# A change to a kernel

A Trainium2 kernel in raw Bass. Each change is traced through the code before it is run; then its result is given, and at the end why.

## The inputs

From the reference program:

~~~python
kernel_name = 'mk_flamingo_gated_d1_seqx_r2_5f55a1'
~~~

The reference program's inputs, by name, type and shape:

~~~text
x: float32 [8, 512, 512]
ctx_1024: float32 [8, 512, 512]
g_xattn: float32 [1]
g_ffn: float32 [1]
L0_xattn_wqg: float32 [512]
L0_xattn_bqg: float32 [512]
L0_xattn_wkg: float32 [512]
L0_xattn_bkg: float32 [512]
L0_xattn_wvg: float32 [512]
L0_xattn_bvg: float32 [512]
L0_xattn_wql: float32 [512]
L0_xattn_bql: float32 [512]
L0_xattn_wkl: float32 [512]
L0_xattn_bkl: float32 [512]
L0_xattn_wvl: float32 [512]
L0_xattn_bvl: float32 [512]
L0_xattn_wp: float32 [512]
L0_xattn_bp: float32 [512]
L0_ffn_w1: float32 [2048, 512]
L0_ffn_b1: float32 [2048]
L0_ffn_w2: float32 [512, 2048]
L0_ffn_b2: float32 [512]
~~~

## The kernel

This version passes the check below. Parts that the changes do not touch are left out, as marked.

~~~python
from contextlib import ExitStack
import concourse.bass as bass
from concourse import mybir
P = 128
F32 = mybir.dt.float32
BF16 = mybir.dt.bfloat16
F16 = mybir.dt.float16
I16 = mybir.dt.int16
ALU = mybir.AluOpType
ACT = mybir.ActivationFunctionType
AX = mybir.AxisListType
EPS = 1e-5
QP = 127.0
MIN_RANGE = 1e-6
MAGIC = 12582912.0
def gated_xattn_ffn(nc, x, ctx, ctxT, gates, cols, turned, b2, rows, blocks, w1T, w2T, out):
    B, N, D = x.shape
    HID = w1T.shape[1]
    NH = D // P
    NT = N // P
    KH = HID // P
    T = B * NT
    SCALE = float(D) ** -0.5
    PIECES = 8
    PW = NH * HID // PIECES
    SLOTS = 3
    CH = 4
    CW = KH // CH * N
    SPILLED = B - SLOTS
# ... lines 30 to 33 left out
    HN = N // 2
    assert (B, N, D, HID) == (8, 512, 512, 2048)
# ... lines 36 to 40 left out
    spill = nc.dram_tensor("spilled_hidden", (SPILLED * CH, P, CW), F32, kind="Internal").ap()
    with ExitStack() as es:
        def sb(name, shape, dt):
            return es.enter_context(nc.sbuf_tensor(name, shape, dt))
        def sem(name):
            return es.enter_context(nc.semaphore(name))
        X = sb("X", [P, B, NT, D], F32)
        w1q = sb("w1q", [P, NH * HID], BF16)
        w2q = sb("w2q", [P, KH * D], F16)
        ring = sb("ring", [P, SLOTS * CH, CW], F32)
        mid = sb("mid", [P, 3072], F32)
        ident = sb("ident", [P, P], F32)
        small = sb("small", [P, 528], F32)
        taken = [0]
        def part(n):
            taken[0] += n
            assert taken[0] <= 528
            return small[:, taken[0] - n:taken[0]]
        identb = part(P // 2).bitcast(BF16)
        colv = part(9 * NH + KH)
        acol = part(65)
        st = part(NT * 6).rearrange("p (i e) -> p i e", e=6)
        mv = part(NT * 2).rearrange("p (i e) -> p i e", e=2)
        ve1, nmean1, rstd1, nmr1 = (part(NT) for _ in range(4))
        wp2, nb, Z, rZ, rw = (part(2 * NH) for _ in range(5))
        half, ve2, sums, nmean, ssq, mxd, rstd, recs = (part(T) for _ in range(8))
        b2t = small[:, 0:D]
        tg = sb("tg", [P, 2], F32)
# ... lines 69 to 74 left out
        flat = ring[:, :, :].rearrange("p c n -> p (c n)")
        place = [0]
        def cut(n):
            place[0] += n
            assert place[0] <= 2 * CH * CW
            return flat[:, place[0] - n:place[0]]
        y_first = flat[:, 0:NT * D].rearrange("p (i k d) -> p i k d", i=NT, k=NH)
# ... lines 82 to 84 left out
        cT_sb = [cut(NT * D).rearrange("p (h i n) -> p h i n", h=NH, i=NT) for _ in range(2)]
        q_sb = [cut(NT * D).rearrange("p (i h d) -> p i h d", i=NT, h=NH) for _ in range(2)]
        sq_sb = cut(NT * D).rearrange("p (i d) -> p i d", i=NT)
        E_sb = cut(2 * D).rearrange("p (j e) -> p j e", e=P)
# ... lines 89 to 91 left out
        c_sb = cut(D)
        row_vectors = sq_sb[0:1, 0:3, :].rearrange("p i d -> p (i d)")
        ones = cut(P)
        w_stage = flat[:, 2 * CH * CW:]
# ... lines 96 to 98 left out
        M_sb = [w2f[:, 2048 + 512 * m:2560 + 512 * m].rearrange("p (h e) -> p h e", h=NH) for m in range(2)]
        bvb = w2f[:, 3072:4096].rearrange("p (j r) -> p j r", r=P)
        Rh = mid[:, 0:512]
        rowc = mid[:, 512:1024]
        ksum = mid[:, 1024:1536].rearrange("p (h e) -> p h e", h=NH)
# ... lines 104 to 109 stand in the diff
        blocks_r = ring[:, :, :].bitcast(F16)
        blocks_w = mid[:, :].bitcast(F16).rearrange("p (s k n) -> p s k n", s=SLOTS, n=HN)
        w2v = w2q[:, :].rearrange("p (k n) -> p k n", k=KH)
        B11, B12, B21, B22 = (w2v[:, HK * r:HK * r + HK, HN * c:HN * c + HN] for r in range(2) for c in range(2))
        T1, T2, T3, T4 = B12, blocks_w[:, 0], blocks_w[:, 2], blocks_w[:, 1]
        hq16 = w1q[:, :].bitcast(I16).rearrange("p (c k n) -> p c k n", c=CH, n=N)
        WQ, BQ, WV, BV = \
            [[colv[:, (4 * g + c) * NH:(4 * g + c + 1) * NH] for g in range(2)] for c in range(4)]
        WP = colv[:, 8 * NH:9 * NH]
        B1 = colv[:, 9 * NH:9 * NH + KH]
        PS = es.enter_context(nc.psum_tensor("PS", [P, 8, 512], F32))
        psG = PS[:, 0:2, 0:2 * P + 4].rearrange("p a (h e) -> p a h e", h=2)[:, :, :, 0:P]
        psS = PS[:, 0:2, P:P + 2]
        psT = PS[:, 2:4, :].rearrange("p a (h e) -> p (a h) e", e=P)
        psR = PS[:, 4:6, :].rearrange("p a (h e) -> p (a h) e", e=P)
        psA = PS[0:64, 4, 0:P]
        psK = PS[0:64, 5, :]
        psC = PS[:, 7, :]
        OUT_BANK = [0, 1, 6, 7]
        def spread(bank):
            return PS[:, bank, 0:P]
        H_BANK = [0, 1, 2, 3, 6, 7]
# ... lines 132 to 138 stand in the diff
        x_in = [sem(f"x_in{b}") for b in range(B)]
        k_in = [sem(f"k_in{s}") for s in range(2)]
        cT_in = [sem(f"cT_in{s}") for s in range(2)]
        first_in = sem("first_in")
        w1_in = [sem(f"w1_in{k}") for k in range(NH)]
        w2_in = [sem(f"w2_in{n}") for n in range(2)]
        zeroed = sem("zeroed")
        ident_ready = sem("ident_ready")
# ... lines 147 to 149 left out
        setup = sem("setup")
# ... lines 151 to 153 left out
        yf_done, x0_done = sem("yf_done"), sem("x0_done")
# ... lines 155 to 161 left out
        o_done, x2_done, nm_done, sq_done, mxd_done = (sem(n) for n in
            ("o_done", "x2_done", "nm_done", "sq_done", "mxd_done"))
        early_step = sem("early_step")
        first_rz, first_rw = sem("first_rz"), sem("first_rw")
        ve_done, last_ve, rstd_done = sem("ve_done"), sem("last_ve"), sem("rstd_done")
        w1_step, w1y_done, w1q_done = (sem(n) for n in ("w1_step", "w1y_done", "w1q_done"))
# ... lines 168 to 174 stand in the diff
        hs_step, hscale = sem("hs_step"), sem("hscale")
        b2_done, xb_done, hy_done, hq_done = (sem(n) for n in ("b2_done", "xb_done", "hy_done", "hq_done"))
        hq_used = [sem(f"hq_used{c}") for c in range(CH - 1)]
        product_done = sem("product_done")
# ... lines 179 to 185 left out
        def key_tile(b, i):
            k = k_sb[b % 2][:, i]
            return bass.AP(tensor=k.tensor, offset=k.offset, ap=[k.ap[0], [PAIR, NH // 2], [P + 1, 2], [1, P]])
# ... lines 189 to 192 left out
        def wait(eng, semaphore, n):
            if n > 0:
                eng.wait_ge(semaphore, n)
        def groups(eng, body):
            for g in range(B):
                body(g, g % SLOTS, g // SLOTS, g == B - 1)
        def positions(eng, body):
            for p in range(B):
                body(p, (p + SPILLED) % B, (p + SPILLED) % SLOTS, p // SLOTS, p % 2)
        def place_of(p):
            return (p + SPILLED) % B, (p + SPILLED) % SLOTS
        def numbers(p, rows, k):
            y = ring16[:, place_of(p)[1] * CH + 2 * k:place_of(p)[1] * CH + 2 * k + 2, 0:CW]
            return y.rearrange("p c (k n) -> p c k n", n=N)[:, :, :, HN * rows:HN * rows + HN]
        def own(p, c):
            return blocks_r[:, place_of(p)[1] * CH + c, CW:2 * CW].rearrange("p (k n) -> p k n", n=HN)
# ... lines 209 to 227 left out
        def sums_of(p, n):
            if (p, n) == (B - 1, 1):
                return PS[:, 4:6, 0:HN]
            return PS[:, bank_of(p, n), :].rearrange("p (j n) -> p j n", j=2)
        def quarter_of(p, rows, cols):
            return X[:, place_of(p)[0], 2 * rows:2 * rows + 2, HN * cols:HN * cols + HN]
# ... lines 234 to 241 left out
        def _(sp):
            def load_x(b):
                sp.dma_start(X[:, b, :, :], x_v[b]).then_inc(x_in[b], 16)
            def load_k(b):
                wait(sp, ks_step, 3 * (b - 1))
                wait(sp, g_done, b - 1)
                k, c = k_flat[b % 2], ctx_v[b].rearrange("p i d -> p (i d)")
                sp.dma_start(k[:, P + 1:P + 1 + RUNS * PAIR].rearrange("p (r e) -> p r e", e=PAIR)[:, :, 0:2 * P],
                             c[:, P:P + RUNS * 2 * P].rearrange("p (r e) -> p r e", e=2 * P)).then_inc(k_in[b % 2], 16)
                sp.dma_start(keys(b, 0, 0, 0), c[:, 0:P]).then_inc(k_in[b % 2], 16)
                sp.dma_start(keys(b, NT - 1, NH // 2 - 1, 1), c[:, NT * D - P:NT * D]).then_inc(k_in[b % 2], 16)
            def load_cT(b):
                wait(sp, o_done, 4 * (b - 1))
                sp.dma_start(cT_sb[b % 2], ctxT[b]).then_inc(cT_in[b % 2], 16)
            def load_w1(k):
                sp.dma_start(w_stage.rearrange("p (k a n) -> p k a n", k=NH, n=PW)[:, k], w1_v[:, k]).then_inc(w1_in[k], 16)
            def load_w2(q):
                if q < PIECES - 1:
                    sp.wait_ge(w1q_done, q + 1)
                else:
                    sp.wait_ge(w1v_done, 1)
                sp.dma_start(w_stage[:, bass.ds(q * PW, PW)].rearrange("p (k n) -> p k n", n=D),
                             w2_v[q]).then_inc(w2_in[2 * q // PIECES], 16)
            sp.dma_start(X[:, 0, 0:2, :], x_v[0][:, 0:2, :]).then_inc(first_in, 16)
            sp.dma_start(X[:, 0, 2:4, :], x_v[0][:, 2:4, :]).then_inc(x_in[0], 16)
# ... lines 267 to 277 left out
            for b in range(2, B):
                if b + 1 < B:
                    load_k(b + 1)
                if b + 2 < B:
                    load_x(b + 2)
                load_cT(b)
                if b == 2:
# ... lines 285 to 294 stand in the diff
                        if p < PLAIN:
                            sp.wait_ge(hq_done, KH * p + (c + 1) * KH // CH)
                        elif c == 0:
                            sp.wait_ge(s2_done, count(p))
                            sp.wait_ge(s3_done, count(p))
                            sp.wait_ge(multiplied, TURN[p, 1])
                        elif c == 1:
                            sp.wait_ge(multiplied, TURN[p, 5])
                        elif c == 2:
                            sp.wait_ge(a22_done, count(p))
                            sp.wait_ge(s4_done, count(p))
                            sp.wait_ge(multiplied, TURN[p, 6])
                        else:
                            sp.wait_ge(multiplied, TURN[p, 2])
                        if p == 0 and c == 0:
                            for n in range(SLOTS):
                                sp.wait_ge(spilled[n], 16 * CH * len(range(n, SPILLED, SLOTS)) + 1)
                        sp.dma_start(ring[:, place_of(p)[1] * CH + c, :],
                                     spill[place_of(p + SLOTS)[0] * CH + c]).then_inc(back_in[place_of(p)[1]][c], 16)
                if p >= 1:
                    g = place_of(p - 1)[0]
                    if p <= PLAIN:
                        sp.wait_ge(out_done, NT * (p + 2))
                    else:
                        sp.wait_ge(added, TURN[p - 1, 4])
                    sp.wait_ge(xb_done, 2 * p)
                    sp.dma_start(out_v[g], X[:, g, :, :]).then_inc(stored, 16)
            g = place_of(B - 1)[0]
            sp.wait_ge(xb_done, 2 * B)
            sp.wait_ge(added, TURN[B - 1, 7])
            sp.dma_start(out_v[g, :, 2:4, HN:D], X[:, g, 2:4, HN:D]).then_inc(stored, 16)
            sp.wait_ge(added, TURN[B - 1, 3])
            sp.dma_start(out_v[g, :, 0:2, :], X[:, g, 0:2, :]).then_inc(stored, 16)
            for j in range(2):
                sp.wait_ge(added, TURN[B - 1, 4] + j)
                sp.dma_start(out_v[g, :, 2 + j, 0:HN], X[:, g, 2 + j, 0:HN]).then_inc(stored, 16)
# ... lines 331 to 337 stand in the diff
            nc.gpsimd.memset(sel, 0.0).then_inc(zeroed, 1)
            nc.gpsimd.memset(first_row, 0.0).then_inc(zeroed, 1)
            nc.gpsimd.memset(ones, 1.0).then_inc(ones_ready, 1)
            for s in range(2):
                nc.gpsimd.memset(k_sb[s][:, :, :, P:P + 1], 1.0).then_inc(consts, 1)
            pool.wait_ge(zeroed, 3)
            nc.gpsimd.affine_select(out=ident[:, :], in_=ident[:, :], compare_op=ALU.not_equal, fill=1.0, base=0,
                                    pattern=[[-1, P]], channel_multiplier=1).then_inc(ident_ready, 1)
# ... lines 346 to 350 left out
            def rstd_x(b):
                pool.wait_ge(aggr_done, 4 * b + 4)
                wait(pool, q_done, 4 * b)
                nc.gpsimd.tensor_scalar(ve1[:, :], mv[:, :, 1], EPS, 1.0, ALU.add, ALU.mult).then_inc(ln_step, 1)
# ... lines 355 to 359 left out
            def key_sum(b):
# ... lines 361 to 363 left out
                nc.gpsimd.tensor_tensor(total, key_tile(b, 0), key_tile(b, 1), ALU.add).then_inc(ks_step, 1)
                for i in range(2, NT):
                    pool.wait_ge(ks_step, 3 * b + i - 1)
                    nc.gpsimd.tensor_tensor(total, total, key_tile(b, i), ALU.add).then_inc(ks_step, 1)
# ... lines 368 to 370 left out
            def weighted(b):
                pool.wait_ge(rz_done, b + 1)
                nc.gpsimd.tensor_tensor(rw[:, :], rZ[:, :], wp2[:, :], ALU.mult).then_inc(rw_done, 1)
# ... lines 374 to 377 left out
            def rstd_out(b):
                if b < B - 1:
                    pool.wait_ge(sq_done, 4 * b + 4)
                    nc.gpsimd.tensor_scalar(ve2[:, 4 * b:4 * b + 4], ssq[:, 4 * b:4 * b + 4], 1.0 / D, EPS,
                                            ALU.mult, ALU.add).then_inc(ve_done, 1)
# ... lines 383 to 386 left out
                nc.gpsimd.tensor_tensor(rstd[:, 4 * b:4 * b + 4], ve2[:, 4 * b:4 * b + 4], half[:, 0:4],
                                        ALU.pow).then_inc(rstd_done, 1)
            def quantise_w1(q):
                pool.wait_ge(w1_step, 4 * NH + 4)
                w = w_stage[:, q * PW:q * PW + PW]
                nc.gpsimd.tensor_scalar(w, w, ISW1, MAGIC, ALU.mult, ALU.add).then_inc(w1y_done, 1)
                pool.wait_ge(w1y_done, q + 1)
                nc.gpsimd.tensor_scalar(w1q[:, q * PW:q * PW + PW], w, -MAGIC, 1.0, ALU.add, ALU.mult).then_inc(w1q_done, 1)
            pool.wait_ge(consts, 9)
            for b in range(-2, B + 1):
                if b + 2 < B:
                    rstd_x(b + 2)
                if b == B - 2:
# ... lines 400 to 403 left out
                    for i in range(NT):
                        nc.gpsimd.tensor_scalar(y_first[:, i].rearrange("p k d -> p (k d)"), X[:, 0, i, :],
                                                nmean[:, i:i + 1], rstd[:, i:i + 1], ALU.add, ALU.mult).then_inc(yf_done, 1)
# ... lines 407 to 420 left out
                        quantise_w1(q)
                if b == B:
                    rstd_out(b - 1)
                if 0 <= b < B - 2:
# ... lines 425 to 430 stand in the diff
                w = w_stage[:, q * CW:(q + 1) * CW]
                nc.gpsimd.tensor_scalar(w, w, ISW2, MAGIC, ALU.mult, ALU.add).then_inc(w2y_done, 1)
# ... lines 433 to 438 stand in the diff
            pool.wait_ge(weight_sums, 1)
            pool.wait_ge(h_done, KH * (B - 1))
            nc.gpsimd.tensor_tensor(T2, T3, B11, ALU.add).then_inc(weight_sums, 1)
        @block.scalar
        def _(act):
            act.dma_start(row_vectors, rows).then_inc(rows_in, 16)
            act.dma_start(colv[:, :], cols).then_inc(cols_in, 16)
            act.dma_start(tg[:, :], gates.to_broadcast([P, 2])).then_inc(gates_in, 16)
# ... lines 447 to 449 left out
            nc.scalar.activation(tg[:, :], tg[:, :], ACT.Tanh).then_inc(tanh_ready, 1)
            def squares(b, tiles):
                out = q_sb[0].rearrange("p i h d -> p i (h d)") if b == B - 1 else sq_sb
                if b < B - 1:
                    wait(act, mxd_done, b)
                if b < B - 2:
                    act.wait_ge(x2_done, 4 * b + 4)
                    nc.scalar.activation(nmean[:, 4 * b:4 * b + 4], sums[:, 4 * b:4 * b + 4], ACT.Copy,
                                         scale=-1.0 / D).then_inc(nm_done, 4)
                for i in tiles:
                    t = 4 * b + i
                    if b >= B - 2:
                        act.wait_ge(x2_done, t + 1)
                        nc.scalar.activation(nmean[:, t:t + 1], sums[:, t:t + 1], ACT.Copy,
                                             scale=-1.0 / D).then_inc(nm_done, 1)
                    act.wait_ge(nm_done, t + 1)
                    nc.scalar.activation(out[:, i, :], X[:, b, i, :], ACT.Square, bias=nmean[:, t:t + 1],
# ... lines 467 to 486 left out
            def normalise(b):
                act.wait_ge(nmr_done, b + 1)
                wait(act, g_done, b - 1)
                for i in range(NT if b > 1 else 2):
                    nc.scalar.activation(q_sb[b % 2][:, i].rearrange("p h d -> p (h d)"), X[:, b, i, :], ACT.Identity,
# ... lines 492 to 499 left out
            def quantise_last_w1():
                act.wait_ge(w1_step, 4 * NH + 4)
                w = w_stage[:, (PIECES - 1) * PW:PIECES * PW]
                nc.scalar.activation(w, w, ACT.Copy, scale=ISW1, bias=MAGIC).then_inc(w1a_step, 1)
                act.wait_ge(w1a_step, 1)
                nc.scalar.activation(w1q[:, (PIECES - 1) * PW:PIECES * PW], w, ACT.Copy, scale=1.0,
                                     bias=-MAGIC).then_inc(w1v_done, 1)
# ... lines 507 to 509 left out
            for g in range(2):
                for h in range(NH):
                    nc.scalar.activation(W2o[:, NH * g + h, :], PS[:, 2 + g, h * P:(h + 1) * P], ACT.Copy,
# ... lines 513 to 520 left out
            nc.scalar.activation(bpt, psC, ACT.Copy, scale=tg[:, 0:1]).then_inc(scaled, 1)
            for b in range(B):
# ... lines 523 to 534 left out
                elif b == B - 1:
# ... lines 536 to 542 left out
            act.wait_ge(xT_done, 1)
            act.wait_ge(xs_step, 5)
            for k in (1, 3):
                nc.scalar.activation(ring16[:, 3, k * N:(k + 1) * N], PS[:, 2 + k, :], ACT.Copy,
                                     scale=ISX).then_inc(ya_done, 1)
            act.wait_ge(scales, 1)
            def group(g, s, turn, last):
                act.wait_ge(spilled[s], 16 * CH * turn + 1)
                for h in range(KH):
# ... lines 552 to 559 stand in the diff
                    nc.scalar.activation(ring[:, s * CH + c, (h % CH) * N:(h % CH + 1) * N], PS[:, hidden_bank(s, h), :], ACT.Gelu,
                                         scale=SC1, bias=bias1[:, h:h + 1]).then_inc(gelu_done, 1)
            groups(act, group)
            act.wait_ge(h_done, KH * B)
            act.dma_start(b2t, b2.to_broadcast([P, D])).then_inc(b2_in, 16)
            act.wait_ge(hscale, 1)
            for k in range(2 * KH // CH):
                c, n = k // (KH // CH), k % (KH // CH)
                a = N // 2 if k == 0 else 0
                nc.scalar.activation(hq16[:, c, n, a:N], ring[:, (SPILLED % SLOTS) * CH + c, n * N + a:(n + 1) * N],
                                     ACT.Copy, scale=ISH).then_inc(hy_done, 1)
            def chunk(s, turn, c, n):
                act.wait_ge(back_in[s][c], 16 * turn + 1)
                nc.scalar.activation(ring16[:, s * CH + c, 0:CW], ring[:, s * CH + c, :], ACT.Copy,
                                     scale=ISH).then_inc(hy_done, n)
            def rows_of(p):
                for c in range(CH - 1 if p == 0 else 0, CH):
                    chunk(place_of(p)[1], p // SLOTS, c, KH // 2 if p == 0 else KH // CH)
# ... lines 578 to 580 left out
            def plain_a22(p):
                if p == PLAIN:
                    act.wait_ge(hq_used[2], PLAIN + 1)
# ... lines 584 to 595 left out
        def _(dve):
            V = nc.vector
            dve.sem_inc(out_done, 2 * NT)
            def normalise(b):
                dve.wait_ge(nmr_done, b + 1)
                for i in (2, 3):
                    V.tensor_scalar(q_sb[b % 2][:, i].rearrange("p h d -> p (h d)"), X[:, b, i, :], rstd1[:, i:i + 1],
                                    nmr1[:, i:i + 1], ALU.mult, ALU.add).then_inc(q_done, 1)
            def tile_statistics(b, tiles):
                for i in tiles:
# ... lines 606 to 610 left out
                    V.bn_stats(st[:, i, :], X[:, b, i, :]).then_inc(bn_done, 1)
# ... lines 612 to 635 left out
            def key_rows(b):
                dve.wait_ge(sk_done, b + 1)
                wait(dve, r_done, b)
                V.scalar_tensor_tensor(Rh[0:64, :], psK, acol[0:64, 64:65], rowc[0:64, :], ALU.add,
                                       ALU.mult).then_inc(rh_done, 1)
            def scores(b):
                dve.wait_ge(r_done, b + 1)
                dve.wait_ge(gw_done, 2 * b + 2)
                for j in range(2 * NH):
                    V.tensor_tensor_reduce(S_sb[:, j, :], S_sb[:, j, :], psR[:, j, :], -SCALE, 3.0e38, ALU.add, ALU.min,
                                           nb[:, j:j + 1]).then_inc(s_done, 1)
            def largest_square(b):
                dve.wait_ge(sq_done, 4 * b + 4)
                V.tensor_reduce(mxd[:, 4 * b:4 * b + 4], sq_sb, AX.X, ALU.max).then_inc(mxd_done, 1)
            def largest_of_tiles(b, tiles):
                out = q_sb[0].rearrange("p i h d -> p i (h d)") if b == B - 1 else sq_sb
                for i in tiles:
                    dve.wait_ge(sq_done, 4 * b + i + 1)
                    mm = V.tensor_reduce(mxd[:, 4 * b + i:4 * b + i + 1], out[:, i], AX.X, ALU.max)
                if NT - 1 in tiles:
                    mm.then_inc(mxd_done, 1)
            def w1_max(pieces):
                for n in pieces:
                    dve.wait_ge(w1_in[n // 4], 16)
                    V.tensor_reduce(w1max[:, n:n + 1], w_stage[:, n * HID // 4:(n + 1) * HID // 4], AX.X, ALU.max,
                                    apply_absolute_value=True).then_inc(w1_step, 1)
            def w1_scale():
                dve.wait_ge(w1_all, 1)
                V.tensor_reduce(W1ALL, spread(6), AX.X, ALU.max).then_inc(w1_step, 1)
# ... lines 665 to 668 left out
            def w2_max(k):
                dve.wait_ge(w2_in[k // 2], 16 * PIECES // 2)
                V.tensor_reduce(w2max4[:, k:k + 1], w_stage[:, k * CW:(k + 1) * CW], AX.X, ALU.max,
                                apply_absolute_value=True).then_inc(w2_step, 1)
# ... lines 673 to 676 left out
            def weighted(b):
                dve.wait_ge(rz_done, b + 1)
                V.tensor_tensor(rw[:, :], rZ[:, :], wp2[:, :], ALU.mult).then_inc(rw_done, 1)
# ... lines 680 to 682 left out
            def half_weighted(g):
# ... lines 684 to 687 left out
                V.tensor_tensor(rw[:, heads], rZ[:, heads], wp2[:, heads], ALU.mult).then_inc(first_rw if g == 0 else rw_done, 1)
# ... lines 689 to 691 left out
            def constant_row(b):
# ... lines 693 to 695 left out
                V.tensor_tensor(c_sb, psC, bpt, ALU.add).then_inc(row_done, 1)
            def value_weights(b):
                dve.wait_ge(tn_done, 2 * b + 1)
                for h in range(NH):
                    dve.wait_ge(tl_done, NH * b + h + 1)
                    V.scalar_tensor_tensor(M_sb[b % 2][:, h, :], psT[:, h, :], WV[0][:, h:h + 1], M_sb[b % 2][:, h, :],
                                           ALU.mult, ALU.add).then_inc(m_done, 1)
            def add_product(b, tiles):
                for i in tiles:
                    dve.wait_ge(o_done, 4 * b + i + 1)
                    V.scalar_tensor_tensor(X[:, b, i, :], PS[:, OUT_BANK[i], :], 1.0, X[:, b, i, :], ALU.mult, ALU.add,
                                           accum_out=sums[:, 4 * b + i:4 * b + i + 1]).then_inc(x2_done, 1)
            def weight_constants():
                dve.wait_ge(cols_in, 16)
                dve.wait_ge(tanh_ready, 1)
                for g in range(2):
                    V.tensor_scalar(wp2[:, NH * g:NH * g + NH], WP, 2.0, tg[:, 0:1], ALU.mult, ALU.mult)
                dve.wait_ge(ident_ready, 1)
                V.tensor_copy(identb[:, :], ident[:, :]).then_inc(setup, 1)
                dve.wait_ge(setup, 1)
            statistics(0)
            weight_constants()
            normalise(0)
            statistics(1)
            dve.wait_ge(blocks_in, 32)
            for b in range(-1, B):
                if 1 <= b and b + 2 < B:
# ... lines 723 to 730 left out
                if b == B - 2:
                    dve.wait_ge(w1_step, 4 * NH)
                    V.tensor_reduce(W1MAX, w1max, AX.X, ALU.max).then_inc(w1_step, 1)
# ... lines 734 to 748 left out
                elif b >= 0:
# ... lines 750 to 774 left out
            dve.wait_ge(mxd_done, B - 1)
# ... lines 776 to 779 left out
            V.tensor_scalar(ve2[:, T - 4:T], ssq[:, T - 4:T], 1.0 / D, EPS, ALU.mult, ALU.add).then_inc(last_ve, 1)
            largest_of_tiles(B - 1, range(NT - 1, NT))
            dve.wait_ge(last_ve, 1)
            V.reciprocal(recs[:, T - 4:T], ve2[:, T - 4:T]).then_inc(xs_step, 1)
            dve.wait_ge(mxd_done, B)
            dve.wait_ge(xs_step, 1)
            V.tensor_tensor(mxd[:, T - 4:T], mxd[:, T - 4:T], recs[:, T - 4:T], ALU.mult).then_inc(xs_step, 1)
            dve.wait_ge(early_step, 2)
            dve.wait_ge(xs_step, 2)
            V.tensor_reduce(XMAX, mxd[:, :], AX.X, ALU.max).then_inc(xs_step, 1)
            dve.wait_ge(x_all, 1)
            V.tensor_reduce(XALL, spread(0), AX.X, ALU.max).then_inc(xs_step, 1)
            dve.wait_ge(xs_pow, 1)
            dve.wait_ge(rstd_done, B)
            V.tensor_scalar(ISX, XROOT, QP, QP / MIN_RANGE, ALU.mult, ALU.min).then_inc(xs_step, 1)
            dve.wait_ge(xs_step, 5)
            def x_scale():
                V.reciprocal(SX, ISX).then_inc(xs_step, 1)
                dve.wait_ge(xs_step, 6)
                V.tensor_tensor(SC1, SX, SW1, ALU.mult).then_inc(xs_step, 1)
                dve.wait_ge(xs_step, 7)
                V.tensor_scalar(bias1[:, :], B1, SC1, None, ALU.mult).then_inc(scales, 1)
            def quantise_first():
                yt = ring16[:, 3, 0:NH * N].rearrange("p (k n) -> p k n", k=NH)
                def shifted(k):
                    V.tensor_scalar(yt[:, k], PS[:, 2 + k, :], ISX, None, ALU.mult).then_inc(y_done, 2)
                def integers(k):
                    if k % 2 == 0:
                        dve.wait_ge(y_done, k + 2)
                    else:
                        dve.wait_ge(ya_done, (k + 1) // 2)
                    V.tensor_copy(xqT[:, 0, k], yt[:, k]).then_inc(x0_done, 1)
                dve.wait_ge(xT_done, 1)
                dve.wait_ge(o_done, 4 * B)
                shifted(0)
                integers(0)
# ... lines 816 to 843 stand in the diff
                        n = (c - (CH - 2)) * (KH // CH) + k
                        dve.wait_ge(gelu_done, KH * B - 2 * KH // CH + n + 1 + len(H_BANK))
                        V.tensor_reduce(hmax[:, B * CH - 2 + n:B * CH - 1 + n],
                                        ring[:, s * CH + c, k * N:(k + 1) * N], AX.X, ALU.max,
                                        apply_absolute_value=True).then_inc(hm_done, 1)
                    return
                dve.wait_ge(gelu_done, KH * g + (c + 1) * KH // CH + len(H_BANK))
                V.tensor_reduce(hmax[:, bass.ds(CH * g + c, 1)], ring[:, s * CH + c, :], AX.X, ALU.max,
                                apply_absolute_value=True).then_inc(hm_done, 1)
# ... lines 853 to 866 stand in the diff
            V.tensor_scalar(SW2, W2ALL, MIN_RANGE, 1.0 / QP, ALU.max, ALU.mult).then_inc(w2_step, 1)
# ... lines 868 to 881 stand in the diff
            dve.wait_ge(hm_done, MAXIMA + 1)
            V.tensor_reduce(HMAX, hmax[:, :], AX.X, ALU.max).then_inc(hs_step, 1)
            dve.wait_ge(h_all, 1)
            V.tensor_reduce(HALL, spread(5), AX.X, ALU.max).then_inc(hs_step, 1)
# ... lines 886 to 889 left out
            def finish(p, g, par):
                for i in range(NT):
                    if i == NT - 1:
                        first_sum(p + 1)
                    dve.wait_ge(product_done, NT * p + i + 2)
                    xi = X[:, g, i, :]
                    V.scalar_tensor_tensor(xi, PS[:, par * NT + i, :], SC2, xi, ALU.mult, ALU.add).then_inc(out_done, 1)
            def chunk(p, s, c):
                dve.wait_ge(hy_done, KH * p + (c + 1) * KH // CH)
                if c < CH - 1:
                    dve.wait_ge(hq_used[c], p + 1)
                else:
                    dve.wait_ge(product_done, NT * p + 1)
                V.tensor_copy(hq[:, c].rearrange("p k n -> p (k n)"), ring16[:, s * CH + c, 0:CW]).then_inc(hq_done, KH // CH)
            dve.wait_ge(hscale, 1)
            V.tensor_scalar(hq16[:, 0, 0, 0:N // 2], ring[:, (SPILLED % SLOTS) * CH, 0:N // 2], ISH, None,
                            ALU.mult).then_inc(hq_half, 1)
            dve.wait_ge(hq_half, 1)
            V.tensor_copy(hq[:, 0, 0, 0:N // 2], hq16[:, 0, 0, 0:N // 2]).then_inc(hq_half, 1)
            V.scalar_tensor_tensor(SC2, SH, SW2, tg[:, 1:2], ALU.mult, ALU.mult).then_inc(hs_step, 1)
            for k in range(2 * KH // CH):
                c, n = k // (KH // CH), k % (KH // CH)
                a = N // 2 if k == 0 else 0
                dve.wait_ge(hy_done, k + 1)
                V.tensor_copy(hq[:, c, n, a:N], hq16[:, c, n, a:N]).then_inc(hq_done, 1)
                if k == 3:
                    V.tensor_scalar(hq16[:, 2].rearrange("p k n -> p (k n)"), ring[:, (SPILLED % SLOTS) * CH + 2, :], ISH, None,
# ... lines 917 to 925 left out
            def first_sum(p):
                dve.wait_ge(hy_done, KH * p + KH)
                V.tensor_tensor(split(S1(p)), numbers(p, 1, 0), numbers(p, 1, 1), ALU.add).then_inc(s1_done, 1)
# ... lines 929 to 931 left out
            def third_sum(p):
                if p == PLAIN:
                    dve.wait_ge(hq_used[1], PLAIN + 1)
                elif p == PLAIN + 1:
                    dve.wait_ge(product_done, NT * PLAIN + 1)
# ... lines 937 to 939 left out
            def fourth_sum(p):
                dve.wait_ge(s2_done, count(p))
                if p == PLAIN:
                    dve.wait_ge(hq_used[0], PLAIN + 1)
# ... lines 944 to 946 left out
            def add_bias(p, half):
                xg = X[:, place_of(p)[0], 2 * half:2 * half + 2, :]
                V.tensor_tensor(xg, xg, b2t.rearrange("p (i d) -> p i d", i=1).to_broadcast([P, 2, D]),
                                ALU.add).then_inc(xb_done, 1)
            def add_quarter(p, product, bank, rows, cols):
                dve.wait_ge(multiplied, TURN[p, product])
                x = quarter_of(p, rows, cols)
                V.scalar_tensor_tensor(x, sums_of(p, bank), SC2, x, ALU.mult, ALU.add).then_inc(added, 1)
            def plain(p, g, s, par):
# ... lines 956 to 958 left out
                dve.wait_ge(hq_used[1], PLAIN + 1)
# ... lines 960 to 963 left out
            def position(p, g, s, turn, par):
# ... lines 965 to 1009 left out
                for j in range(2):
                    dve.wait_ge(multiplied, TURN[p, 4] + j)
                    x = X[:, g, 2 + j, 0:HN]
                    V.scalar_tensor_tensor(x, sums_of(p, 1)[:, j], SC2, x, ALU.mult, ALU.add).then_inc(added, 1)
# ... lines 1014 to 1016 left out
        def _(pe):
# ... lines 1018 to 1022 left out
            def gram(b):
                pe.wait_ge(k_in[b % 2], key_loads(b))
                pe.wait_ge(q_done, 4 * b + 4)
                for h in range(NH):
                    if h % 2 == 0:
                        wait(pe, x2_done, 4 * (b - 2) + h // 2 + 1)
                    for i in range(NT):
                        first = h % 2 * P
                        mm = nc.tensor.matmul(PS[:, h // 2, h % 2 * (P + 1):h % 2 * (P + 1) + P + 1], q_sb[b % 2][:, i, h, :],
                                              k_sb[b % 2][:, i, h // 2, first:first + P + 1],
                                              start=(i == 0), stop=(i == NT - 1))
                mm.then_inc(g_done, 1)
# ... lines 1035 to 1038 left out
            def turn_columns(b):
                pe.wait_ge(a_done, b + 1)
                nc.tensor.transpose(psA, acol[:, 0:64], ident[:, :]).then_inc(aT_done, 1)
            def rank_terms(b):
                pe.wait_ge(L_done, b + 1)
                pe.wait_ge(rh_done, b + 1)
                for g in range(2):
                    mm = nc.tensor.matmul(PS[:, 4 + g, :], L_sb[32 * g:32 * g + 32, :], Rh[32 * g:32 * g + 32, :],
                                          start=True, stop=True)
                mm.then_inc(r_done, 1)
            def turn_weights(b):
                wait(pe, m_done, 4 * b)
                wait(pe, tn_done, 2 * b)
                for j in range(2 * NH):
                    if j % 2 == 0:
                        pe.wait_ge(en_done, 8 * b + j + 2)
                    mm = nc.tensor.transpose(psT[:, j, :], E_sb[:, j, :], ident[:, :])
                mm.then_inc(t_done, 1)
            def constant_sums(b):
# ... lines 1058 to 1060 left out
                for h in range(NH):
                    for g in range(2):
                        mm = nc.tensor.matmul(psC[:, h * P:(h + 1) * P], bvb[:, NH * g + h, :], Tn_sb[:, NH * g + h, :],
                                              start=(g == 0), stop=(g == 1))
                mm.then_inc(c_done, 1)
            def value_product(b):
# ... lines 1067 to 1070 left out
                for i in range(NT):
                    if b == B - 2 and OUT_BANK[i] == 6:
                        pe.wait_ge(w1_step, 4 * NH + 2)
                    nc.tensor.matmul(PS[:, OUT_BANK[i], :], first_row[32 * i:32 * i + 32, :], c_sb[32 * i:32 * i + 32, :],
# ... lines 1075 to 1077 left out
                for i in range(NT):
                    for h in range(NH):
                        mm = nc.tensor.matmul(PS[:, OUT_BANK[i], h * P:(h + 1) * P], cT_sb[b % 2][:, h, i, :],
                                              M_sb[b % 2][:, h, :], start=False, stop=(h == NH - 1))
                    mm.then_inc(o_done, 1)
            pe.wait_ge(ident_ready, 1)
# ... lines 1084 to 1086 left out
            for n, bank in enumerate((2, 3, 7)):
                mm = nc.tensor.matmul(PS[:, bank, :], ones[0:1, :], row_vectors[:, n * D:(n + 1) * D], start=True, stop=True)
            mm.then_inc(spread_done, 1)
# ... lines 1090 to 1093 left out
            for b in range(-1, B):
# ... lines 1095 to 1110 left out
                    constant_sums(b)
                if b == B - 2:
                    pe.wait_ge(w1_step, 4 * NH + 1)
                    across(6, W1MAX).then_inc(w1_all, 1)
                if b + 1 < B:
# ... lines 1116 to 1133 stand in the diff
            pe.wait_ge(tn_done, 2 * B)
            pe.wait_ge(s_done, 8 * B)
            for i in range(NT):
                pe.wait_ge(yf_done, i + 1)
                for k in range(NH):
                    mm = nc.tensor.transpose(PS[:, 2 + k, i * P:(i + 1) * P], y_first[:, i, k, :], ident[:, :])
            mm.then_inc(xT_done, 1)
# ... lines 1141 to 1144 left out
            pe.wait_ge(xs_step, 3)
            across(0, XMAX).then_inc(x_all, 1)
            keep_warm(3, 1)
            pe.wait_ge(xs_step, 4)
            keep_warm(4, 1)
            pe.wait_ge(xs_step, 5)
            keep_warm(2, 1)
            pe.wait_ge(w1q_done, PIECES - 1)
            pe.wait_ge(w1v_done, 1)
# ... lines 1154 to 1174 stand in the diff
            for k in range(KH // CH):
                pe.wait_ge(gelu_done, KH * B - KH // CH + k + 1 + len(H_BANK))
                keep_warm(1, 4)
            pe.wait_ge(hm_done, MAXIMA)
            keep_warm(1, 4)
# ... lines 1180 to 1184 left out
            def plain(p, par):
                pe.wait_ge(out_done, NT * (p + 1))
                for c in range(CH):
# ... lines 1188 to 1190 left out
                    for k, i in pairs:
# ... lines 1192 to 1194 left out
                        elif p == 0 and kk == 0 and i == NT // 2:
                            pe.wait_ge(hq_done, 1)
                        elif i == 0:
                            pe.wait_ge(hq_done, KH * p + kk + 1)
                        mm = nc.tensor.matmul(PS[:, par * NT + i, :], hq[:, c, k, i * P:(i + 1) * P], w2v[:, kk, :],
                                              start=(kk == 0), stop=(kk == KH - 1))
                        if kk == KH - 1:
                            mm.then_inc(product_done, 1)
                    if c < CH - 1:
                        mm.then_inc(hq_used[c], 1)
            def product(p, bank, left, right, start):
                for j in range(2):
                    for k in range(HK):
                        mm = nc.tensor.matmul(sums_of(p, bank)[:, j], left[:, k, j * P:(j + 1) * P], right[:, k, :],
                                              start=(start and k == 0 and (j == 0 or (p, bank) == (B - 1, 1))),
                                              stop=(k == HK - 1), skip_group_check=True)
                    if (p, j) == (B - 1, 0) and right is T4:
                        mm.then_inc(multiplied, 1)
                mm.then_inc(multiplied, 1)
# ... lines 1214 to 1226 left out
            def position(p, g, s, turn, par):
# ... lines 1228 to 1255 left out
def kernel(**inputs):
# ... lines 1257 to 1261 left out
    B, N, D = v["x"].shape
    NH = D // P
# ... lines 1264 to 1303 left out
~~~

## The check

Each version is built for the chip and then run in the instruction-level simulator with its race detector on. The run must end, and the outputs must be finite and agree with the reference within bounds. A version can fail by a data race, a semaphore race, a deadlock, NaN or inf, wrong values, a read of memory that it has not written, or a refusal by the build. The simulator fills memory that was never written with NaN and refuses most reads of bytes that still belong to an earlier tile.

## Change 1, to the kernel above

~~~diff
--- before.py
+++ after.py
@@ -104,6 +104,19 @@
         bpt = mid[:, 1536:2048]
         S_sb = mid[:, 2048:3072].rearrange("p (j e) -> p j e", e=P)
         xqT = mid[:, :].bitcast(BF16).rearrange("p (s k n) -> p s k n", s=SLOTS, k=NH)
+        xqB = mid[:, :].bitcast(BF16).rearrange("p (s t m) -> p s t m", s=SLOTS, t=NT)
+        def turned_block(g, k):
+            return xqB[:, g % SLOTS].rearrange("p t (k i w) -> p k i t w", k=NH, i=NT)[:, k]
+        def rounded_rows(g):
+            return ring[:, XQ_CHUNK[g], XQ_AT[g]:XQ_AT[g] + CW // 2].bitcast(BF16)
+        def turned_rows(g):
+            return ring[:, T_CHUNK[g], T_AT[g]:T_AT[g] + CW // 2].bitcast(BF16)
+        XQ_CHUNK = [None, 6, 7, 4] + [g % SLOTS * CH + 2 for g in range(4, B)]
+        XQ_AT = [None, 0, 0, 0] + [0] * (B - 4)
+        T_CHUNK = [None, 6, 7, 6] + [g % SLOTS * CH + 2 for g in range(4, B)]
+        T_AT = [None, CW // 2, CW // 2, 0] + [CW // 2] * (B - 4)
+        BY_VECTOR, BY_GPSIMD = (1, 3), (2, 4, 5, 6, 7)
+        TURNED = (1, 3, 2, 4, 5, 6, 7)
         ring16 = ring[:, :, :].bitcast(I16)
         hq = w1q[:, :].bitcast(F16).rearrange("p (c k n) -> p c k n", c=CH, n=N)
         blocks_h = w1q[:, :].bitcast(F16).rearrange("p (c k n) -> p c k n", c=CH, n=HN)
@@ -132,7 +145,6 @@
         def hidden_bank(s, h):
             return H_BANK[(KH * s + h) % len(H_BANK)]
         assert KH * SLOTS % len(H_BANK) == 0
-        psX = PS[:, 4:6, :].bitcast(BF16).rearrange("p a (k n) -> p (a k) n", n=N)
         cols_in, gates_in, rows_in, blocks_in, b2_in = (sem(n) for n in
             ("cols_in", "gates_in", "rows_in", "blocks_in", "b2_in"))
         spread_done, scaled = sem("spread_done"), sem("scaled")
@@ -168,7 +180,9 @@
         w1_all, w2_all, x_all, h_all = (sem(n) for n in ("w1_all", "w2_all", "x_all", "h_all"))
         w2_step, w2y_done, w2q_done = (sem(n) for n in ("w2_step", "w2y_done", "w2q_done"))
         xs_step, xs_pow, scales = (sem(n) for n in ("xs_step", "xs_pow", "scales"))
-        y_done, xq_done, xT_done, xqT_done = (sem(n) for n in ("y_done", "xq_done", "xT_done", "xqT_done"))
+        y_done, xT_done = sem("y_done"), sem("xT_done")
+        rounded_v, rounded_g, rounding_g, turned_x = (sem(n) for n in ("rounded_v", "rounded_g", "rounding_g", "turned_x"))
+        moved = [sem(f"moved{g}") for g in range(B)]
         h_done, gelu_done, hm_done = (sem(n) for n in ("h_done", "gelu_done", "hm_done"))
         spilled = [sem(f"spilled{s}") for s in range(SLOTS)]
         back_in = [[sem(f"back_in{s}_{c}") for c in range(CH)] for s in range(SLOTS)]
@@ -285,10 +299,26 @@
                     load_w1(3)
             for q in range(PIECES):
                 load_w2(q)
+            def move(g):
+                sp.wait_ge(turned_x, NT * (TURNED.index(g) + 1))
+                if g >= SLOTS:
+                    sp.wait_ge(h_done, KH * (g - SLOTS + 1))
+                for a in range(NT):
+                    for t in range(NT):
+                        sp.dma_start(xqB[32 * a:32 * a + 32, g % SLOTS, t, :],
+                                     turned_rows(g)[32 * t:32 * t + 32, a * D:(a + 1) * D]).then_inc(moved[g], 16)
+            move(1)
             for g in range(SPILLED):
                 for c in range(CH):
+                    if (g, c) == (0, CH - 1):
+                        move(3)
                     sp.wait_ge(gelu_done, KH * g + (c + 1) * KH // CH + len(H_BANK))
                     sp.dma_start(spill[g * CH + c], ring[:, (g % SLOTS) * CH + c, :]).then_inc(spilled[g % SLOTS], 16)
+                if g == 0:
+                    move(2)
+                elif g > 1:
+                    move(g + 2)
+            move(B - 1)
             for p in range(B):
                 if p + SLOTS < B:
                     for c in range(CH):
@@ -331,7 +361,7 @@
             sp.wait_ge(stored, 16 * (B - 1 + 4))
         @block.gpsimd
         def _(pool):
-            for semaphore in [xqT_done, hm_done, product_done] + spilled + hq_used + [a for c in back_in for a in c]:
+            for semaphore in [hm_done, product_done] + spilled + hq_used + [a for c in back_in for a in c]:
                 pool.sem_inc(semaphore, 1)
             nc.gpsimd.memset(ident[:, :], 0.0).then_inc(zeroed, 1)
             nc.gpsimd.memset(half[:, :], -0.5).then_inc(consts, 1)
@@ -425,6 +455,24 @@
                     weighted(b + 1)
             pool.wait_ge(xs_step, 4)
             nc.gpsimd.tensor_tensor(XROOT, XALL, half[:, 0:1], ALU.pow).then_inc(xs_pow, 1)
+            def round_rows(g):
+                n = BY_GPSIMD.index(g)
+                if g == 2:
+                    pool.wait_ge(mxd_done, B)
+                    pool.wait_ge(rounded_v, 2)
+                else:
+                    pool.wait_ge(spilled[g % SLOTS], 16 * CH * (g // SLOTS) + 1)
+                    pool.wait_ge(hm_done, CH * (g - SLOTS + 1) + 1)
+                pool.wait_ge(xs_step, 8)
+                y = ring[:, 5 if g == 2 else g % SLOTS * CH + 3, :]
+                for i in range(NT):
+                    nc.gpsimd.tensor_scalar(y[:, i * D:(i + 1) * D], X[:, g, i, :], nmean[:, 4 * g + i:4 * g + i + 1],
+                                            rstd[:, 4 * g + i:4 * g + i + 1], ALU.add, ALU.mult).then_inc(rounding_g, 1)
+                pool.wait_ge(rounding_g, (NT + 1) * n + NT)
+                nc.gpsimd.tensor_scalar(y, y, MAGIC, 1.0, ALU.add, ALU.mult).then_inc(rounding_g, 1)
+                pool.wait_ge(rounding_g, (NT + 1) * (n + 1))
+                nc.gpsimd.tensor_scalar(rounded_rows(g), y, -MAGIC, 1.0, ALU.add, ALU.mult).then_inc(rounded_g, 1)
+            round_rows(2)
             pool.wait_ge(w2_step, 8)
             pool.wait_ge(mxd_done, B)
             for n, q in enumerate(range(CH)):
@@ -433,6 +481,8 @@
                 pool.wait_ge(w2y_done, n + 1)
                 nc.gpsimd.tensor_scalar(w2q[:, q * CW:(q + 1) * CW], w, -MAGIC, 1.0,
                                         ALU.add, ALU.mult).then_inc(w2q_done, 1)
+            for g in BY_GPSIMD[1:]:
+                round_rows(g)
             pool.wait_ge(w2q_done, CH)
             pool.wait_ge(h_done, KH * (B - 2))
             nc.gpsimd.tensor_tensor(T3, B22, B12, ALU.subtract).then_inc(weight_sums, 1)
@@ -552,8 +602,12 @@
                     c = h // (KH // CH)
                     if h == 0:
                         act.wait_ge(hm_done, turn * (CH * SLOTS) + 1)
+                    if g == 1 and h == KH // 4:
+                        act.wait_ge(rounded_g, 1)
                     if g == 1 and h == KH // 2:
-                        act.wait_ge(xT_done, 3)
+                        act.wait_ge(moved[3], 16 * NT * NT)
+                    if g == 1 and h == 3 * KH // 4:
+                        act.wait_ge(moved[2], 16 * NT * NT)
                     if g == 2 and h % (KH // CH) == 0:
                         act.wait_ge(w2q_done, c + 1)
                     act.wait_ge(h_done, KH * g + h + 1)
@@ -816,28 +870,24 @@
                 shifted(2)
                 for k in range(1, NH):
                     integers(k)
-            def quantise_x(g, s, turn):
-                if isinstance(g, int) and g == 2:
-                    s = 1
-                    dve.wait_ge(xT_done, 2)
-                    dve.wait_ge(xq_done, 4)
+            def quantise_x(g):
+                n = BY_VECTOR.index(g)
+                dve.wait_ge(xs_step, 8)
+                yt = ring16[:, 4, n * NT * D:(n + 1) * NT * D].rearrange("p (i d) -> p i d", i=NT)
+                for i in range(NT):
+                    V.tensor_scalar(yt[:, i, :], X[:, g, i, :], nmean[:, 4 * g + i:4 * g + i + 1],
+                                    rstd[:, 4 * g + i:4 * g + i + 1], ALU.add, ALU.mult).then_inc(y_done, 1)
+                dve.wait_ge(y_done, 4 * n + 8)
+                V.tensor_copy(rounded_rows(g), yt.rearrange("p i d -> p (i d)")).then_inc(rounded_v, 1)
+            def turn_x(g):
+                if g in BY_VECTOR:
+                    dve.wait_ge(rounded_v, BY_VECTOR.index(g) + 1)
                 else:
-                    dve.wait_ge(spilled[s], 16 * CH * turn + 1)
-                if isinstance(g, int) and g >= SLOTS:
-                    dve.wait_ge(hm_done, CH * (g - SLOTS + 1) + 1)
-                dve.wait_ge(xs_step, 8)
-                yt = ring16[:, s * CH + 3, 0:NT * D].rearrange("p (i d) -> p i d", i=NT)
-                xq = ring[:, s * CH + 2, 0:CW // 2].bitcast(BF16)
+                    dve.wait_ge(rounded_g, BY_GPSIMD.index(g) + 1)
+                rows = rounded_rows(g).rearrange("p (i k a w) -> p i k a w", i=NT, k=NH, w=32)
+                out = turned_rows(g).rearrange("p (a k i w) -> p i k a w", a=NT, k=NH, w=32)
                 for i in range(NT):
-                    V.tensor_scalar(yt[:, i, :], X[:, g, i, :],
-                                    nmean[:, bass.ds(4 * g + i, 1)], rstd[:, bass.ds(4 * g + i, 1)],
-                                    ALU.add, ALU.mult).then_inc(y_done, 1)
-                dve.wait_ge(y_done, 4 * g + 4)
-                V.tensor_copy(xq, yt.rearrange("p i d -> p (i d)")).then_inc(xq_done, 4)
-            def evacuate(g, s):
-                dve.wait_ge(xT_done, g + 1)
-                for n in range(2):
-                    V.tensor_copy(xqT[:, s, 2 * n:2 * n + 2], psX[:, 2 * n:2 * n + 2]).then_inc(xqT_done, 1)
+                    V.transpose(out[:, i], rows[:, i]).then_inc(turned_x, 1)
             def group_max(g, s, c):
                 if isinstance(g, int) and g == B - 1 and c >= CH - 2:
                     for k in range(KH // CH):
@@ -853,14 +903,15 @@
             quantise_first()
             x_scale()
             V.tensor_scalar(rstd[:, :], rstd[:, :], ISX, None, ALU.mult).then_inc(xs_step, 1)
-            quantise_x(1, 1, 0)
-            for k in range(CH - 1):
+            quantise_x(1)
+            turn_x(1)
+            quantise_x(3)
+            turn_x(3)
+            for k in range(CH):
                 w2_max(k)
-            evacuate(1, 1)
-            w2_max(CH - 1)
             dve.wait_ge(w2_step, 4)
             V.tensor_reduce(W2MAX, w2max4, AX.X, ALU.max).then_inc(w2_step, 1)
-            quantise_x(2, 2, 0)
+            turn_x(2)
             dve.wait_ge(w2_all, 1)
             V.tensor_reduce(W2ALL, spread(4), AX.X, ALU.max).then_inc(w2_step, 1)
             dve.wait_ge(w2_step, 6)
@@ -868,14 +919,10 @@
             dve.wait_ge(w2_step, 7)
             V.reciprocal(ISW2, SW2).then_inc(w2_step, 1)
             def group(g, s, turn, last):
-                if g > 1 and not last:
-                    quantise_x(g + 1, (s + 1) % SLOTS, turn + (s + 1) // SLOTS)
                 group_max(g, s, 0)
                 group_max(g, s, 1)
-                if g == 0:
-                    evacuate(2, 2)
-                if g > 1 and not last:
-                    evacuate(g + 1, (s + 1) % SLOTS)
+                if 2 <= g < B - 2:
+                    turn_x(g + 2)
                 group_max(g, s, 2)
                 group_max(g, s, 3)
             groups(dve, group)
@@ -1116,18 +1163,6 @@
                     rank_terms(b + 1)
                 if b >= 0:
                     value_product(b)
-            def transposes(g, s):
-                if g == 1:
-                    pe.wait_ge(x0_done, NH)
-                pe.wait_ge(xqT_done, 2 * g - 1)
-                if g == 2:
-                    s = 1
-                xq = ring[:, s * CH + 2, 0:CW // 2].bitcast(BF16).rearrange("p (i k d) -> p i k d", i=NT, k=NH)
-                for i in range(NT):
-                    pe.wait_ge(xq_done, 4 * (g - 1) + i + 1)
-                    for k in range(NH):
-                        mm = nc.tensor.transpose(psX[:, k, i * P:(i + 1) * P], xq[:, i, k, :], identb[:, :])
-                mm.then_inc(xT_done, 1)
             pe.sem_inc(gelu_done, len(H_BANK))
             w1v = w1q[:, :].rearrange("p (k n) -> p k n", k=NH)
             pe.wait_ge(m_done, 4 * B)
@@ -1154,21 +1189,20 @@
             def group(g, s, turn, last):
                 for h in range(KH):
                     if g == 1 and h == 1:
-                        pe.wait_ge(xqT_done, 3)
                         pe.wait_ge(w2_step, 5)
                         across(4, W2MAX).then_inc(w2_all, 1)
-                    if h == (KH // 2 if g == 0 else KH // 4 if g == 1 else 3 * KH // 4) and not last:
-                        if g == 1:
-                            pe.wait_ge(w2_step, 6)
-                        transposes(g + 1, (s + 1) % SLOTS)
                     pe.wait_ge(gelu_done, KH * g + h + 1)
                     for k in range(NH):
                         if h == 0 and g == 0:
                             pe.wait_ge(x0_done, k + 1)
-                        elif h == 0 and k % 2 == 0:
-                            pe.wait_ge(xqT_done, 2 * g + k // 2)
-                        mm = nc.tensor.matmul(PS[:, hidden_bank(s, h), :], w1v[:, k, h * P:(h + 1) * P], xqT[:, s, k, :],
-                                              start=(k == 0), stop=(k == NH - 1))
+                        elif h == 0 and k == 0:
+                            pe.wait_ge(moved[g], 16 * NT * NT)
+                        hidden, w = PS[:, hidden_bank(s, h), :], w1v[:, k, h * P:(h + 1) * P]
+                        if g == 0:
+                            mm = nc.tensor.matmul(hidden, w, xqT[:, 0, k, :], start=(k == 0), stop=(k == NH - 1))
+                        else:
+                            mm = nc.tensor.matmul(hidden.rearrange("p (i t w) -> p i t w", i=NT, t=NT), w, turned_block(g, k),
+                                                  start=(k == 0), stop=(k == NH - 1))
                     mm.then_inc(h_done, 1)
             groups(pe, group)
             pe.wait_ge(w2q_done, 4)
~~~

### Trace

1. The diff by hunk (CW = 2048, NT = NH = CH = 4, KH = 16, SLOTS = 3).
- View hunk: `xqB` is `mid` as bf16 [p, s, t, 512]. `turned_block` (on `xqB`), `rounded_rows` and `turned_rows` are new, the last two on `ring` chunks 4, 6, 7 and `g % SLOTS * CH + 2`.
- `psX` (banks 4, 5) is removed.
- Semaphores: `xq_done` and `xqT_done` go. `rounded_v`, `rounded_g`, `rounding_g`, `turned_x` and `moved[0..7]` come.
- SP: `move(g)` issues 16 SBUF-to-SBUF DMAs into `xqB`, placed among the spills.
- Pool: the `xqT_done` pre-increment is dropped. `round_rows(2)` and `round_rows(4..7)` are added.
- ACT: three waits in group 1 replace `xT_done, 3`.
- DVE: `quantise_x` is rewritten, `turn_x` uses `V.transpose`, and `evacuate` is removed.
- PE: `transposes` is removed. The matmuls wait on `moved[g]` and use 4-D operands.

2. Does the layout give the same product? Token column = i·128 + 32t + w and feature = k·128 + 32a + w'. `rows[:, i]` holds partition 32t+w, free (k, a, w'). The Trainium skill, VectorE: DVE Perf Modes, says the DVE transpose turns 32×32 blocks only. The result is partition 32t+w', free (a, k, i, w) in `turned_rows`. The DMA takes partitions 32t.., columns `a * D:(a + 1) * D` = (k, i, w), to partitions 32a.., slot t. So `xqB[32a+w', s, t, (k i w)]` is feature k·128+32a+w' of token (i, t, w). `turned_block` reads (i, t, w), which matches `"p (i t w) -> p i t w"`. The indices agree.

3. Are the operands legal? The transpose is bf16, SBUF to SBUF, 128 partitions, with three free dims on each side. The moving operand has three free dims and 512 columns into one bank. The DMAs are bf16 to bf16 from SP, with no cast, partitions in dim 0. Pool touches only SBUF. Whether the builder accepts a 4-D `V.transpose` pattern, the Trainium skill does not say. Visible semaphores grow by 4 + 8 − 2 = 10; the total cannot be formed because lines are left out.

4. Counts.
- `y_done` is 4 after two `shifted` calls, 8 after `quantise_x(1)`, 12 after `quantise_x(3)`. The waits `4 * n + 8` are 8 and 12.
- DVE turns in the order 1, 3, 2, then `turn_x(g + 2)` for g = 2..5, which equals `TURNED`.
- `moved[g]` ends at 16·16 = 256, and every wait asks for the full 256.
- `rounding_g` rises by 5 a call; the waits are 4, 5, then 9, 10.
- SP issues move 1, 3 (before chunk 3 of spill 0), 2, then 4, 5, 6 after spills 2, 3, 4, then 7. All seven are issued.

5. Deadlock? `move(3)` waits `turned_x` 8 and `h_done` 16. PE group 0 needs `x0_done` and GELUs of group 0 only. PE group 1 waits `moved[1]`, then `w2_step` 5, which DVE gives before `turn_x(2)`. `round_rows(2)` needs `mxd_done`, `rounded_v` 2 and `xs_step` 8, all given before that. ACT group 1 waits `moved[2]`; `move(2)` stands behind spill (0, 3), which needs group 0 GELUs only. `round_rows(4)` needs `spilled[1]` 65 and `hm_done` 9. Both come before `turn_x(4)` in DVE group 2, and SP spills group 1 before `move(4)`. `round_rows(7)` needs `spilled[1]` 129 and `hm_done` 21, given in group 4; `turn_x(7)` is in group 5. No cycle appears.

6. Chunk 4. `quantise_x(1)` and `(3)` write int16 halves 0 and 1 of chunk 4. Then `rounded_rows(3)` is chunk 4, floats 0..1023, the bytes of half 0. Half 0 was read by the copy of `quantise_x(1)`; `turn_x(1)` waits `rounded_v` 1 before that overwrite, which closes it. ACT group 1, h = 0, writes `ring[:, 4, 0:512]`. `turn_x(3)` reads floats 0..1023 of chunk 4. ACT waits `h_done` 17 for h = 0; PE's h = 0 waits `moved[1]` only, which follows `turned_x` 4. That point lies before `quantise_x(3)` on DVE. The wait `hm_done, turn * 12 + 1` is 1 for turn 0, met by the pre-increment. `spilled[1]` ≥ 1 is likewise pre-met. PE's wait `w2_step, 5`, which does follow `turn_x(3)`, stands at `h == 1`, after matmul h = 0 has been issued.

7. Does another chain order GELU (1, 0) after `turn_x(3)`? The waits ACT has passed by then:
- `scales` 1 comes from `x_scale`, before `quantise_x(1)`.
- `h_done` 1..16 come from PE group 0, whose own waits are `x0_done` and `gelu_done`; ahead of it on PE stand waits on `w1q_done`, `w1v_done`, `xs_step` ≤ 5 and others, none of which needs `quantise_x(3)`. Pool's `quantise_w1` precedes `round_rows(2)`.
- `h_done` 17 comes after `moved[1]`. SP had seen only `turned_x` 4 when it issued those DMAs. `move(3)` sits later on SP, and its waits pass nothing back to `moved[1]`.

The new ACT waits are at h = 4 (`rounded_g` 1, chunk 5), h = 8 (`moved[3]`, chunk 6) and h = 12 (`moved[2]`, chunk 7). None stands at h = 0. In the passing code DVE staged in chunks 6 and 7, under `xT_done, 3` at h = 8, and chunk 4 needed no guard. So the GELU write to `ring[:, 4, 0:512]` is unordered against the DVE copy into `rounded_rows(3)` and against the reads of `turn_x(3)`. In time DVE probably finishes first, since PE group 0 is 64 matmuls, but no semaphore chain makes it so. This is a data race.

8. Chunk 6. `turn_x(3)` writes floats 0..1023 over `rounded_rows(1)`, which `turn_x(1)` read. `quantise_x(3)` with its waits on `y_done` 12 and `rounded_v` 2 lies between them on the FIFO queue. `move(1)` reads floats 1024..2047, which are disjoint. GELU h = 10 overwrites that half after `h_done` 27, which follows `moved[1]`.

9. Chunks 5 and 7. Pool's `y` is chunk 5 after `mxd_done, B`; ACT overwrites it at h = 4 behind `rounded_g` 1. Chunk 7 is overwritten at h = 12 behind `moved[2]`. For g ≥ 4, chunks +2 and +3 are written after `spilled` and `hm_done`, and ACT overwrites them after `h_done`, which follows `moved[g]`. These hold.

10. `mid`. `move(g ≥ 3)` waits `h_done, KH * (g - 2)`, so the old slot's readers are done. Slots 1 and 2 alias `ksum`, `bpt` and `S_sb`; the moves follow `turned_x`, which DVE raises after `xs_step` 8. The attention readers of those are partly left out.

11. Removed waits. `across(4, W2MAX)` lost `xqT_done, 3`, which guarded `psX`, now gone. Bank 4 was last read in `quantise_first` (k = 2) on DVE, before `w2_step` 5. Bank 5 (k = 3) is next written much later.

12. Values. Pool rounds by adding and removing MAGIC on separately written fp32, and the integers within ±127 are exact in bf16.

13. Weighing. The unordered pair on chunk 4 in steps 6 and 7 holds on every schedule and rests on printed lines. A refusal of the 4-D transpose at build would come earlier but rests on unknown builder behaviour. The forecast is a data race between GELU (1, 0) and `quantise_x(3)`/`turn_x(3)`.

Verdict before the run: it fails with a data race (chance of passing: 12 in 100).

### Result

The version failed with a data race.

~~~text
RaceCondition: Single-core race (core 0)
WRITE(ring) without proper synchronization with prior op READ(ring) which is DVE instruction #392, but this WRITE is only synchronized with DVE instructions through #386.
Prior Instruction I-2183 : DVE StreamTranspose wait:S[rounded_v]>=2 out=[dt.bfloat16@ring_set+24576:[[49152, 128], [128, 4], [512, 4], [1, 32]]] in=[dt.bfloat16@ring_set+16384:[[49152, 128], [1, 512]]]  update:S[turned_x]++1
Current Instruction I-1232 : ACT Activation wait:S[h_done]>=17 out=[dt.float32@ring_set+8192:[[24576, 128], [1, 512]]] in=[dt.float32@PS_set+3072:[[4096, 128], [1, 512]], dt.float32@bias1_set:[[16, 128], [1, 1]], dt.float32@sc_set+13:[[24, 128], [1, 1]], 0] func=ActivationFunctionType.Gelu  update:S[gelu_done]++1
~~~

## Trying a fix

Steps 6 and 7 found this fault. The Activation waiting on `h_done` 17 is GELU (1, 0), writing float 8192, the start of chunk 4; the `StreamTranspose` at bf16 offset 16384 is the first read of `turn_x(3)`. ACT needs `turned_x` 8 before `h == 0`.

~~~diff
--- before.py
+++ after.py
@@ -603,4 +603,6 @@
                     if h == 0:
                         act.wait_ge(hm_done, turn * (CH * SLOTS) + 1)
+                    if g == 1 and h == 0:
+                        act.wait_ge(turned_x, 2 * NT)
                     if g == 1 and h == KH // 4:
                         act.wait_ge(rounded_g, 1)
~~~

`turned_x` reaches 8 only after both turns, so chunk 4's writes and reads precede the GELUs of group 1. DVE needs nothing from ACT group 1 to get there, so no cycle forms. Later increments follow the eight on DVE. Chunks 5, 6 and 7 have their own waits. The remaining risk is a second hidden race, in `mid` or in left-out readers, or wrong values from the 4-D operands. Chance of passing: 77 in 100.

The patched version passed the check.

The run confirms that the wait closes the reported race and that the 4-D operands build and give values within bounds in the simulator; the patched version was not run on a chip. The patch cures the fault and keeps the whole change. It gives up the overlap of GELU (1, 0) with `turn_x(3)`. For h = 0 alone a count of 6 would do, since it covers the first two transposes, whose rows are `ring[:, 4, 0:512]`.

## Why change 1 failed

The rule comes from the Trainium skill, "Trainium Architecture — The Big Picture": engines run in parallel and synchronize only through semaphores. Before the change, batch 3 was staged in chunks 2 and 3, after `spilled` and `hm_done`, so the first GELU of group 1 met no staged rows. A chip is exposed too: if DVE lags, batch 3's rows or the GELU output are overwritten; how often is not run.

The trace in hindsight. The forecast of the trace was right, by the right cause. Steps 6 and 7 decided it, and they hold.

One false detail is in step 8: "`quantise_x(3)` with its waits on `y_done` 12 and `rounded_v` 2". The wait on `rounded_v` 2 is in `turn_x(3)`. It still comes before the transposes that write chunk 6, so the step's conclusion holds. Step 6 says that PE's h = 0 waits `moved[1]` only. PE also waits `gelu_done` 17 there, which six pre-increments and eleven GELUs of group 0 meet, so it adds no order after `turn_x(3)`.

Step 10 rested partly on left-out readers of `mid`, and step 11's "next written much later" on left-out lines. Step 7's "DVE probably finishes first" was a guess, not run. The build accepted the 4-D `V.transpose`, which settles the doubt in steps 3 and 13. The patched version keeps step 2's layout, confirmed in the simulator only.

To carry over. When a change moves staging data into another chunk of a shared buffer, find the first later write to those bytes by each other engine and follow its semaphore chain back to the last read or write of the staged data. A wait placed one loop trip later does not cover the first trip.
